# A change to a kernel

A Trainium2 kernel in raw Bass. Each change is traced through the code before it is run; then its result is given, and at the end why.

## The inputs

The reference program's inputs, by name, type and shape:

~~~text
x: float32 [8, 256, 512]
ctx_2048: float32 [8, 256, 512]
L0_attn_Wq: float32 [2048, 512]
L0_attn_bq: float32 [2048]
L0_attn_Wk: float32 [512, 512]
L0_attn_bk: float32 [512]
L0_attn_Wv: float32 [512, 512]
L0_attn_bv: float32 [512]
L0_attn_Wo: float32 [512, 2048]
L0_xattn_ssm_kernel: float32 [32, 512]
L0_xattn_D: float32 [32]
L0_ffn_gate_w: float32 [1408, 512]
L0_ffn_up_w: float32 [1408, 512]
L0_ffn_down_w: float32 [512, 1408]
L0_ffn_gate_s: float32 [1408]
L0_ffn_up_s: float32 [1408]
L0_ffn_down_s: float32 [512]
L1_attn_Wqkv: float32 [512, 1536]
L1_attn_q_ln_scale: float32 [512]
L1_attn_k_ln_scale: float32 [512]
L1_attn_out_W: float32 [512, 512]
L1_xattn_gamma: float32 []
L1_ffn_Wr: float32 [512, 8]
L1_ffn_br: float32 [8]
L1_ffn_Wd: float32 [8, 512, 16]
L1_ffn_bd: float32 [8, 16]
L1_ffn_Wu: float32 [8, 16, 512]
L1_ffn_bu: float32 [8, 512]
~~~

## The kernel

This version passes the check below. Parts that the changes do not touch are left out, as marked.

~~~python
from contextlib import ExitStack
import concourse.bass as bass
from concourse import mybir
P = 128
B, S, D = 8, 256, 512
# ... lines 6 to 11 stand in the diff
ACT = mybir.ActivationFunctionType
AX = mybir.AxisListType
class Core:
# ... lines 15 to 20 stand in the diff
    def sem(self, name):
        self.sems.append(self.nc.alloc_semaphore(name=name))
        return self.sems[-1]
    def clear(self):
        self.nc.clear_and_free_semaphores(self.sems)
        self.nc.all_engine_barrier()
        self.sems = []
def ints(x):
    return isinstance(x, int)
def rows(dram, b):
    return dram[bass.ds(b * S, S), :].rearrange("(t p) d -> p t d", p=P)
# ... lines 32 to 34 left out
def over_batches(eng, body, tail=None):
# ... lines 36 to 42 left out
def three_pass(pe, out, whi, wlo, xhi, xlo, start, stop):
    pe.matmul(out, whi, xhi, start=start, stop=False)
# ... lines 45 to 63 stand in the diff
            act.wait_ge(self.loaded[n % self.depth], 16 * (n // self.depth + 1))
            act.activation(self.pieces[n][1], self.buf(n), ACT.Copy).then_inc(self.hi_done, 1)
    def take_lo(self, dve, start, end):
# ... lines 67 to 84 stand in the diff
    def load(self, sp, b, u):
        sp.dma_start(self.x[u][:], rows(self.src, b)).then_inc(self.loaded[u], 16)
    def wait_loaded(self, eng, b, u):
        eng.wait_ge(self.loaded[u], 16 * (b // 2) + 16 if ints(b) else 8 * (b - u) + 16)
    def turn(self, pe, b, u, halves=(0, 1)):
        self.wait_loaded(pe, b, u)
        for r in halves:
            wait_from(pe, self.lo_done, 2 * b + r)
# ... lines 93 to 97 left out
            last.then_inc(self.turned, 1)
    def round_hi(self, act, b, u, halves=(0, 1)):
        for r in halves:
            act.wait_ge(self.turned, 2 * b + r + 1)
            act.activation(self.hi[u][:, 2 * r:2 * r + 2, :], self.bank[:], ACT.Copy).then_inc(self.hi_done, 1)
    def take_lo(self, dve, b, u, halves=(0, 1)):
        for r in halves:
            dve.wait_ge(self.hi_done, 2 * b + r + 1)
            dve.tensor_tensor(self.lo[u][:, 2 * r:2 * r + 2, :], self.bank[:],
                              self.hi[u][:, 2 * r:2 * r + 2, :], ALU.subtract).then_inc(self.lo_done, 1)
    def wait_ready(self, pe, b):
        pe.wait_ge(self.lo_done, 2 * b + 2)
class Norm:
    def __init__(self, core, ctx, name, dst):
        nc = core.nc
        self.core, self.dst = core, dst
        sb = lambda n, s: ctx.enter_context(nc.sbuf_tensor(f"{name}_{n}", s, F32))
# ... lines 115 to 125 left out
        self.stored = core.sem(f"{name}_stored")
# ... lines 127 to 146 left out
    def wait_stored(self, eng, b):
        wait_from(eng, self.stored, 16 * b)
# ... lines 149 to 158 stand in the diff
            pool.memset(core.minus_half[:], -0.5).then_inc(made, 1)
            pool.memset(core.eps[:], EPS).then_inc(made, 1)
            pool.wait_ge(zeroed, 1)
            pool.affine_select(out=core.ident[:], in_=core.ident[:], compare_op=ALU.not_equal, fill=1.0,
                               base=0, pattern=[[-1, P]], channel_multiplier=1).then_inc(made, 1)
# ... lines 164 to 170 stand in the diff
        pb = lambda n, s: ctx.enter_context(nc.psum_tensor(n, s, F32))
# ... lines 172 to 181 stand in the diff
        v1 = sb("v1", [P, T, KVH, HD + 1])
        k_ps = [pb(f"k_ps{t}", [P, W]) for t in range(T)]
        v_ps = [pb(f"v_ps{t}", [P, W]) for t in range(T)]
# ... lines 185 to 188 left out
        v_done, kv_done = core.sem("v_done"), core.sem("kv_done")
# ... lines 190 to 196 stand in the diff
                xt.load(sp, 1, 1)
                def next_loads(b, u):
                    sp.wait_ge(xt.turned, 2 * b - 2)
                    xt.load(sp, b, u)
# ... lines 201 to 210 stand in the diff
                        out = kv[:, bass.ds(b, 1), 2 * j:2 * j + 2, :].rearrange("p a g n -> p (a g) n")
                        act.activation(out, kv_ps[j][:, :, 0:HD + 1], ACT.Copy).then_inc(kv_done, 1)
                def body(b, u, first, last):
# ... lines 214 to 220 left out
                    if not last:
                        xt.round_hi(act, b + 1, 1 - u, [1])
                over_batches(act, body, lambda b, u: copy_kv(b - 1))
            @block.vector
# ... lines 225 to 231 stand in the diff
                        dve.wait_ge(k_mm, T * b + t + 1)
# ... lines 233 to 242 left out
                    for t in range(T):
# ... lines 244 to 246 left out
                        dve.tensor_tensor(v1[:, t, :, 0:HD], v_ps[t][:].rearrange("p (g e) -> p g e", g=KVH),
                                          bv_row[:].rearrange("p (g e) -> p g e", g=KVH), ALU.add).then_inc(v_done, 1)
                over_batches(dve, body)
            @block.tensor
            def _(pe):
# ... lines 252 to 271 left out
                    last.then_inc(kv_mm, 1)
# ... lines 273 to 290 stand in the diff
        sb = lambda n, s, dt=F32: ctx.enter_context(nc.sbuf_tensor(n, s, dt))
# ... lines 292 to 303 stand in the diff
        at = sb("at", [P, T, 2 * HD])
# ... lines 305 to 314 left out
        def steps(b, first):
            for p in range(NP):
                yield p, ([(b, p - 1)] if p else [] if first else [(b - 1, NP - 1)]), \
                    ([(b, p - 2)] if p >= 2 else [] if first else [(b - 1, NP - 2 + p)])
# ... lines 319 to 325 stand in the diff
                split.load(sp, 4)
                def body(b, u, first, last):
                    norm.store(sp, b)
                    if not last and not (ints(b) and b >= B - 2):
                        xt.load(sp, b + 2, u)
                body(0, 0, True, False)
                with sp.Fori(0, (B - 4) // 2) as i:
                    body(2 * i + 1, 1, False, False)
# ... lines 334 to 339 stand in the diff
            def _(pool):
                def body(b, u, first, last):
                    norm.power(pool, b)
                over_batches(pool, body)
# ... lines 344 to 377 left out
            def _(dve):
# ... lines 379 to 383 left out
                def reciprocals(b, p):
# ... lines 385 to 387 left out
                    for t in range(T):
                        dve.tensor_scalar(rn[:, t, :], a_ps[t][:, :, HD], EPS0, None, ALU.add).then_inc(dn_done, 1)
# ... lines 390 to 434 left out
            def _(pe):
                xt.turn(pe, 0, 0)
                def project_q(b, u, p):
                    n = NP * b + p
                    wait_from(pe, sq_done, 2 * n - 2)
                    for h in range(2):
                        cols = slice((2 * p + h) * HD, (2 * p + h + 1) * HD)
# ... lines 442 to 477 left out
                def body(b, u, first, last):
                    xt.wait_ready(pe, b)
                    for p, now, before in steps(b, first):
                        if first:
                            pe.wait_ge(split.lo_done, 2 * p + 2)
# ... lines 483 to 505 left out
def over(eng, n, body, tail=None):
# ... lines 507 to 509 left out
        body(2 * i + 2, 0, False, False)
# ... lines 511 to 536 stand in the diff
            "kpad_zeroed", "kern_loaded", "d_added", "kpad_stored"))
        def copy(eng, n, dst, do):
            def body(b, u, first, last):
                for r in range(2):
                    eng.wait_ge(turned[n], 2 * b + r + 1)
                    out = dst[:, 2 * r:2 * r + 2, :, bass.ds(b, 1)].rearrange("p k s b -> p k (s b)")
                    do(out, ps[n][u][r][:]).then_inc(copied[n], 1)
            over_batches(eng, body)
        with nc.Block() as block:
            @block.sync
            def _(sp):
                sp.wait_ge(kpad_zeroed, 1)
                sp.dma_start(kpad[:, PAD:PAD + D], kernel).then_inc(kern_loaded, 16)
# ... lines 550 to 555 stand in the diff
                sp.wait_ge(d_added, 1)
                sp.dma_start(padded, kpad[:]).then_inc(kpad_stored, 16)
                sp.wait_ge(kpad_stored, 16)
            @block.gpsimd
            def _(pool):
                pool.memset(kpad[:], 0.0).then_inc(kpad_zeroed, 1)
            @block.scalar
            def _(act):
                copy(act, "c", ct, lambda out, in_: act.activation(out, in_, ACT.Copy))
            @block.vector
            def _(dve):
                dve.wait_ge(kern_loaded, 32)
                dve.tensor_tensor(kpad[:, PAD:PAD + 1], kpad[:, PAD:PAD + 1], dcol[:], ALU.add).then_inc(d_added, 1)
                copy(dve, "q", qt, lambda out, in_: dve.tensor_copy(out, in_))
            @block.tensor
            def _(pe):
                def body(b, u, first, last):
                    for n in "cq":
                        pe.wait_ge(loaded[n][u], 16 * (b // 2) + 16 if ints(b) else 8 * (b - u) + 16)
                        wait_from(pe, copied[n], 2 * b - 2)
                        for r in range(2):
# ... lines 577 to 581 left out
                            last_mm.then_inc(turned[n], 1)
                over_batches(pe, body)
def l0_conv_heads(core, ct, qt, ot, padded):
    nc = core.nc
    with ExitStack() as ctx:
        sb = lambda n, s, dt=F32: ctx.enter_context(nc.sbuf_tensor(n, s, dt))
# ... lines 588 to 596 left out
        with nc.Block() as block:
            @block.sync
            def _(sp):
                def body(h, u, first, last):
                    wait_from(sp, conv_mm, h - 1)
                    row = padded[bass.ds(h, 1), 1:1 + D]
                    windows = bass.AP(tensor=row.tensor, offset=row.offset, ap=[[1, P], [1, D]])
                    sp.dma_start(toep[u][:], windows).then_inc(toep_loaded[u], 16)
                over(sp, HC, body)
# ... lines 606 to 618 left out
                def body(h, u, first, last):
                    if not last:
                        products(h + 1, 1 - u)
                    if not first:
                        fold(h - 1, 1 - u)
# ... lines 624 to 632 left out
                def body(h, u, first, last):
                    if not last:
                        squares(h + 1, 1 - u)
                    wait_from(act, pr_done, h - 1)
                    act.wait_ge(conv_mm, h + 1)
                    for lb in range(LB):
                        act.activation(ys[u][:, lb, :], yp[u][:, lb, 0:NCOL], ACT.Copy).then_inc(ys_done, 1)
                over(act, HC, body)
            @block.vector
            def _(dve):
                def terms(h, u):
                    dve.wait_ge(ys_done, LB * h + LB)
                    wait_from(dve, ot_done, h - 1)
                    for d in range(HI):
                        yd = ys[u][:, :, OFF[d]:OFF[d] + RUN[d]]
                        for e, r in ((0, d), (d, HI - d)):
# ... lines 649 to 651 left out
                            lo = (d - e) * B
# ... lines 653 to 661 left out
                def body(h, u, first, last):
                    terms(h, u)
                    if not first:
                        sums(h - 1, 1 - u)
                over(dve, HC, body, lambda h, u: sums(h - 1, 1 - u))
            @block.tensor
            def _(pe):
                def body(h, u, first, last):
                    pe.wait_ge(cc_done, h + 1)
                    pe.wait_ge(sq_done, h + 1)
                    pe.wait_ge(toep_loaded[u], 16 * (h // 2) + 16 if ints(h) else 8 * (h - u) + 16)
                    wait_from(pe, ys_done, LB * h - LB)
                    for lo in range(LB):
                        for li in range(lo + 1):
                            last_mm = pe.matmul(yp[u][:, lo, 0:NCOL], toep[u][:, (lo - li) * P:(lo - li + 1) * P],
# ... lines 677 to 683 stand in the diff
        ps = [[ctx.enter_context(nc.psum_tensor(f"ot_ps{u}{t}", [P, D], F32)) for t in range(T)] for u in range(2)]
        norms = [Norm(core, ctx, f"n2{u}", y) for u in range(2)]
        loaded = [core.sem(f"xr_loaded{b}") for b in range(B)]
        turned = core.sem("ot_turned")
        with nc.Block() as block:
            @block.sync
# ... lines 690 to 697 stand in the diff
            def _(pool):
                for b in range(B):
                    norms[b % 2].power(pool, b // 2)
            @block.tensor
            def _(pe):
                for b in range(B):
                    if b >= 2:
                        pe.wait_ge(norms[b % 2].added, T * (b // 2))
# ... lines 706 to 709 left out
                    last.then_inc(turned, 1)
            @block.vector
            def _(dve):
                for b in range(B):
                    norm = norms[b % 2]
                    dve.wait_ge(turned, b + 1)
                    dve.wait_ge(loaded[b], 16)
# ... lines 717 to 720 left out
                    if b >= 1:
                        norms[1 - b % 2].apply(dve, (b - 1) // 2, xr[b - 1])
# ... lines 723 to 729 stand in the diff
        pb = lambda n, s: ctx.enter_context(nc.psum_tensor(n, s, F32))
# ... lines 731 to 744 stand in the diff
        hm = [sb(f"hm{j}", [P, S]) for j in range(2)]
# ... lines 746 to 752 left out
        def before(b, j, first):
            return [(b, j - 1)] if j else [] if first else [(b - 1, NJ - 1)]
# ... lines 755 to 766 stand in the diff
                    norm.store(sp, b)
                    if not last:
                        xt.load(sp, b + 2, u)
                body(0, 0, True, False)
                with sp.Fori(0, (B - 4) // 2) as i:
                    body(2 * i + 1, 1, False, False)
# ... lines 773 to 778 stand in the diff
            def _(pool):
                over_batches(pool, lambda b, u, first, last: norm.power(pool, b))
# ... lines 781 to 801 left out
            def _(dve):
# ... lines 803 to 805 left out
                def finish(b, u):
                    dve.wait_ge(d_mm, NJ * b + NJ)
# ... lines 808 to 837 left out
            def _(pe):
                xt.turn(pe, 0, 0)
                def gate_up(b, u, j):
                    n, v = NJ * b + j, (u + j) % 2
                    wait_from(pe, hm_done, n - 1)
                    cols = slice(j * P, (j + 1) * P)
# ... lines 844 to 858 left out
                def body(b, u, first, last):
                    xt.wait_ready(pe, b)
                    for j in range(NJ):
                        if first:
                            pe.wait_ge(split.lo_done, 3 * j + 3)
# ... lines 864 to 868 left out
                over_batches(pe, body, lambda b, u: down(b - 1, 1 - u, NJ - 1))
H1, HD1 = 16, 32
# ... lines 871 to 888 stand in the diff
# ... lines 889 to 914 left out
        rows_loaded, set_up, mask_zeroed, xr_loaded = s("rows_loaded"), s("set_up"), s("mask_zeroed"), s("xr_loaded")
# ... lines 916 to 938 left out
# ... lines 939 to 949 stand in the diff
                    sp.dma_start(norm.r[:], rows(x, b)).then_inc(xr_loaded, 16)
                residual(0)
                sp.wait_ge(xt.turned, 2)
                xt.load(sp, 2, 0)
                def body(b, u, more):
                    if more:
                        sp.wait_ge(xt.turned, 2 * b + 4)
                        xt.load(sp, b + 3, 1 - u)
                    if not (ints(b) and b == 0):
                        norm.store(sp, b - 1)
                        sp.wait_ge(norm.stored, 16 * b)
                        residual(b)
                body(0, 0, True)
                with sp.Fori(0, (B - 4) // 2) as i:
                    body(2 * i + 1, 1, True)
# ... lines 965 to 970 stand in the diff
# ... lines 971 to 1015 left out
# ... lines 1016 to 1022 stand in the diff
# ... lines 1023 to 1086 left out
            def _(dve):
# ... lines 1088 to 1112 left out
                def scores(b, u, g):
                    n, i = NG * b + g, g % 2
                    m_ = mask[:].unsqueeze(1).to_broadcast([P, GH, P])
                    for t, p, part in ((0, p0[i], slice(0, P)), (1, p1[i], slice(P, S))):
# ... lines 1117 to 1119 left out
                        dve.tensor_tensor(p[:, :, part], s_ps[0][:], m_, ALU.add).then_inc(s_free[0], 1)
# ... lines 1121 to 1143 left out
                def residual(b):
                    dve.wait_ge(xr_loaded, 16 * b + 16)
                    for t in range(T):
                        dve.wait_ge(o_mm, T * b + t + 1)
                        dve.tensor_tensor(norm.r[:, t, :], p_ps[t][:], norm.r[:, t, :], ALU.add)\
                           .then_inc(p_free[t], 1)
                def statistics(b, count):
                    norm.statistics(dve, b, [(p_free[t], count) for t in range(T)])
                def body(b, u, first, last):
                    for g in range(NG):
# ... lines 1154 to 1169 left out
                        if g == 3 and not first:
                            residual(b - 1)
                        if g == 3 and last:
# ... lines 1173 to 1179 stand in the diff
                    turned_k(0, 0, t)
                xt.take_lo(dve, 1, 1)
# ... lines 1182 to 1190 left out
            def _(pe):
# ... lines 1192 to 1235 left out
                def turn_p(b, g):
                    n, i = NG * b + g, g % 2
                    for m in range(3):
# ... lines 1239 to 1241 left out
                        for h in range(GH):
                            src = p0[i][:, h, :] if m == 0 else p1[i][:, h, (m - 1) * P:m * P]
# ... lines 1244 to 1289 left out
                xt.wait_ready(pe, 0)
# ... lines 1291 to 1297 stand in the diff
                xt.turn(pe, 1, 1)
# ... lines 1299 to 1306 left out
XSCALE = CX ** -0.5
# ... lines 1308 to 1320 stand in the diff
        qs = [sb(f"qs{u}", [P, T, HT, D], F32R) for u in range(2)]
# ... lines 1322 to 1332 left out
        t_ps = [pb(f"e_t_ps{i}", [P, LB, P]) for i in range(2)]
# ... lines 1334 to 1340 stand in the diff
        scale_set, x_scaled = s("scale_set"), s("x_scaled")
# ... lines 1342 to 1360 left out
        def in_buffer(eng, sems, b, u):
            eng.wait_ge(sems[u], 16 * (b // 2) + 16 if ints(b) else 8 * (b - u) + 16)
        def take_lo(eng, b, u, n):
            hi, done, lo, src, mine = (("xh", xh_done, "xl", xs, xl_done) if n == "xl"
                                       else ("ch", ch_done, "cl", cs, cl_done))
            eng.wait_ge(done, b + 1)
            eng.tensor_tensor(parts[lo][:], src[u][:], parts[hi][:], ALU.subtract).then_inc(mine, 1)
        with nc.Block() as block:
            @block.sync
# ... lines 1370 to 1376 stand in the diff
                    sp.wait_ge(cl_done, b + 1)
                    for j in range(HT):
                        for dst, hi, lo, plan in ((qs, "xh", "xl", "hlhl"), (ks, "ch", "cl", "hhll")):
                            for r, part in enumerate(plan):
                                src = parts[hi if part == "h" else lo]
                                sp.dma_start(dst[u][r * CX:(r + 1) * CX, :, j, :].bitcast(F32),
                                             src[j * CX:(j + 1) * CX, :, :].bitcast(F32)).then_inc(stacked[j], 16)
                def residual(b, u):
                    wait_from(sp, o_done, T * (b - 1))
                    sp.dma_start(xr[u][:], rows(x, b)).then_inc(r_loaded[u], 16)
# ... lines 1387 to 1403 left out
                with sp.Fori(0, (B - 4) // 2) as i:
                    body(2 * i + 1, 1, True)
# ... lines 1406 to 1411 stand in the diff
            def _(pool):
# ... lines 1413 to 1416 left out
                def body(b, u, first, last):
                    if not last:
                        scale_x(b + 1, 1 - u)
                        take_lo(pool, b + 1, 1 - u, "cl")
                        take_lo(pool, b + 1, 1 - u, "xl")
                    if not first:
                        norm.power(pool, b - 1)
# ... lines 1424 to 1429 left out
            def _(act):
                act.wait_ge(g_loaded, 16)
                def round_hi(b, u, n):
                    loaded, done, src = (x_loaded, xh_done, xs) if n == "xh" else (c_loaded, ch_done, cs)
# ... lines 1434 to 1439 left out
                    act.activation(parts[n][:], src[u][:], ACT.Copy).then_inc(done, 1)
# ... lines 1441 to 1541 left out
            def _(pe):
# ... lines 1543 to 1546 left out
                def turn_context(b, u, r):
                    in_buffer(pe, c_loaded, b, u)
                    m_bank()
                    for k in range(2):
                        for t in range(T):
                            cols = slice((2 * r + k) * P, (2 * r + k + 1) * P)
# ... lines 1553 to 1610 left out
                def tail(b, u):
# ... lines 1612 to 1615 left out
                    for part in range(PARTS):
                        values(b - 1, 1 - u, 1, part)
# ... lines 1618 to 1624 stand in the diff
        pb = lambda n, s: ctx.enter_context(nc.psum_tensor(n, s, F32))
        norm = Norm(core, ctx, "n6", y)
        wrd = sb("wrd", [P, KT, E + E * R])
# ... lines 1628 to 1634 stand in the diff
        largest = sb("f_largest", [P, T])
# ... lines 1636 to 1646 left out
        h_ps = [pb(f"f_h_ps{u}", [P, T, E + E * R]) for u in range(2)]
# ... lines 1648 to 1654 stand in the diff
        lh_done, largest_done = s("lh_done"), s("largest_done")
# ... lines 1656 to 1658 left out
        with nc.Block() as block:
            @block.sync
            def _(sp):
                def load(b, u):
# ... lines 1663 to 1669 stand in the diff
                sp.dma_start(bias[:, 0, 0:E], br.partition_broadcast(P)).then_inc(w_loaded, 16)
                sp.dma_start(bias[:, 0, E:], bd.partition_broadcast(P)).then_inc(w_loaded, 16)
                load(1, 1)
                sp.dma_start(wu[:], wup).then_inc(w_loaded, 16)
                sp.wait_ge(zeroed, 1)
                sp.dma_start(bup[0:E, :], bu).then_inc(w_loaded, 16)
                residual(0, 0)
# ... lines 1677 to 1695 stand in the diff
                pool.memset(w[:], 0.0).then_inc(prepared, 1)
                pool.memset(bup[:], 0.0).then_inc(zeroed, 1)
                pool.iota(numbers[:, 0, 0, :], pattern=[[1, E]], base=0, channel_multiplier=0,
                          allow_small_or_imprecise_dtypes=True).then_inc(prepared, 1)
                over_batches(pool, lambda b, u, first, last: norm.power(pool, b))
            @block.scalar
            def _(act):
                def turned(b, u):
# ... lines 1704 to 1716 left out
                def body(b, u, first, last):
                    if not last:
                        turned(b + 1, 1 - u)
                    if not first:
                        hidden(b - 1, 1 - u)
                    exponential(b)
# ... lines 1723 to 1725 left out
            def _(dve):
# ... lines 1727 to 1777 left out
                def residual(b, u):
# ... lines 1779 to 1785 left out
                def body(b, u, first, second):
                    shift(b, u)
                    if not first and not second:
                        norm.apply(dve, b - 2)
                    route(b)
                    if not first:
                        residual(b - 1, 1 - u)
# ... lines 1793 to 1806 left out
            def _(pe):
                def turn_x(b, u):
                    pe.wait_ge(x_loaded[u], 16 * (b // 2) + 16 if ints(b) else 8 * (b - u) + 16)
# ... lines 1810 to 1856 left out
def decoder(nc, x, ctx, ctx_rev, wqT, bq, wkT, bk, wvT, bv, woT, ssm_kernel, d_skip, gateT, upT, downT, gate_s,
            up_s, down_s, wqkv, q_scale, k_scale, wout, gamma, wr, br, wdn, bd, wup, bu, out):
    with ExitStack() as stack:
# ... lines 1860 to 1875 stand in the diff
# ... lines 1876 to 1881 left out
    def turned(a):
# ... lines 1883 to 1907 left out
~~~

## The check

Each version is built for the chip and then run in the instruction-level simulator with its race detector on. The run must end, and the outputs must be finite and agree with the reference within bounds. A version can fail by a data race, a semaphore race, a deadlock, NaN or inf, wrong values, a read of memory that it has not written, or a refusal by the build. The simulator fills memory that was never written with NaN and refuses most reads of bytes that still belong to an earlier tile. The race detector takes semaphore waits and drains, with what follows from them, as order. Queue order serves between TensorE's matmuls and transposes, except in the row-tile case below; on another engine it does not order a compute instruction's write after an earlier compute instruction's read, whatever the distance. It also counts as data races, when nothing orders them, two engines on one PSUM bank and 32-partition quadrant, reads included; two matmuls from different row tiles of one tiling mode into one bank and quadrant; and two Pool instructions in which different Q7 cores both read or both write the same 16 partitions, the cores being counted from each operand's start partition. A wait on an engine's compute instruction covers its earlier compute instructions. Most reads of SBUF or PSUM bytes last written under another tensor's name are refused, padding included.

## Change 1, to the kernel above

~~~diff
--- before.py
+++ after.py
@@ -6,6 +6,7 @@
 T = S // P
 KT = D // P
 EPS = 1e-5
+RING = 3 * 2 * D
 F32 = mybir.dt.float32
 F32R = mybir.dt.float32r
 ALU = mybir.AluOpType
@@ -15,6 +16,8 @@
     def __init__(self, nc, ctx):
         self.nc = nc
         self.sems = []
+        self.x0 = ctx.enter_context(nc.sbuf_tensor("x0", [P, T, D], F32))
+        self.ring = ctx.enter_context(nc.sbuf_tensor("ring", [P, RING], F32))
         self.ident = ctx.enter_context(nc.sbuf_tensor("ident", [P, P], F32))
         self.minus_half = ctx.enter_context(nc.sbuf_tensor("minus_half", [P, T], F32))
         self.eps = ctx.enter_context(nc.sbuf_tensor("eps", [P, T], F32))
@@ -45,19 +48,14 @@
     pe.matmul(out, whi, xlo, start=False, stop=False)
     return pe.matmul(out, wlo, xhi, start=False, stop=stop)
 class Split:
-    def __init__(self, core, ctx, name, pieces, size, depth):
-        self.pieces, self.depth = pieces, depth
-        self.stage = [ctx.enter_context(core.nc.sbuf_tensor(f"{name}_stage{i}", [P, size], F32)) for i in range(depth)]
-        self.loaded = [core.sem(f"{name}_loaded{i}") for i in range(depth)]
+    def __init__(self, core, name, ahead, parts):
+        self.pieces = [(dram, hi, lo) for dram, (hi, lo) in zip(ahead.weights, parts, strict=True)]
+        self.buf, self.depth, self.loaded = ahead.buf, ahead.depth, ahead.loaded
         self.hi_done = core.sem(f"{name}_hi_done")
         self.lo_done = core.sem(f"{name}_lo_done")
-    def buf(self, n):
-        _, blocks, width = self.pieces[n][1].shape
-        return self.stage[n % self.depth][:, 0:blocks * width].rearrange("p (a n) -> p a n", a=blocks)
     def load(self, sp, start=0, end=None):
-        for n in range(start, end or len(self.pieces)):
-            if n >= self.depth:
-                sp.wait_ge(self.lo_done, n - self.depth + 1)
+        for n in range(max(start, self.depth), end or len(self.pieces)):
+            sp.wait_ge(self.lo_done, n - self.depth + 1)
             sp.dma_start(self.buf(n), self.pieces[n][0]).then_inc(self.loaded[n % self.depth], 16)
     def round_hi(self, act, start, end):
         for n in range(start, end):
@@ -67,18 +65,32 @@
         for n in range(start, end):
             dve.wait_ge(self.hi_done, n + 1)
             dve.tensor_tensor(self.pieces[n][2], self.buf(n), self.pieces[n][1], ALU.subtract).then_inc(self.lo_done, 1)
+class Ahead:
+    def __init__(self, core, name, src, weights=(), size=RING):
+        self.core, self.src, self.weights, self.size, self.depth = core, src, weights, size, RING // size
+        self.x_loaded = core.nc.alloc_semaphore(name=f"{name}_x_loaded0")
+        self.loaded = [core.nc.alloc_semaphore(name=f"{name}_w_loaded{i}") for i in range(self.depth if weights else 0)]
+    def buf(self, n):
+        _, blocks, width = self.weights[n].shape
+        start = n % self.depth * self.size
+        return self.core.ring[:, start:start + blocks * width].rearrange("p (a n) -> p a n", a=blocks)
+    def load_x(self, sp):
+        sp.dma_start(self.core.x0[:], rows(self.src, 0)).then_inc(self.x_loaded, 16)
+    def load_weights(self, sp):
+        for n in range(min(self.depth, len(self.weights))):
+            sp.dma_start(self.buf(n), self.weights[n]).then_inc(self.loaded[n], 16)
 def blocks_of(dram, first, count, cols):
     return dram[first * P:(first + count) * P, cols].rearrange("(a p) n -> p a n", p=P)
 class Transposed:
-    def __init__(self, core, ctx, name, src):
+    def __init__(self, core, ctx, name, src, ahead):
         nc = core.nc
         self.core, self.src = core, src
         sb = lambda n, s, dt: ctx.enter_context(nc.sbuf_tensor(f"{name}_{n}", s, dt))
-        self.x = [sb(f"x{u}", [P, T, D], F32) for u in range(2)]
+        self.x = [core.x0, sb("x1", [P, T, D], F32)]
         self.hi = [sb(f"xt_hi{u}", [P, KT, S], F32R) for u in range(2)]
         self.lo = [sb(f"xt_lo{u}", [P, KT, S], F32R) for u in range(2)]
         self.bank = ctx.enter_context(nc.psum_tensor(f"{name}_xt_psum", [P, 2, S], F32))
-        self.loaded = [core.sem(f"{name}_x_loaded{u}") for u in range(2)]
+        self.loaded = [ahead.x_loaded, core.sem(f"{name}_x_loaded1")]
         self.turned = core.sem(f"{name}_x_turned")
         self.hi_done = core.sem(f"{name}_xt_hi_done")
         self.lo_done = core.sem(f"{name}_xt_lo_done")
@@ -149,10 +161,14 @@
     def store(self, sp, b, row=None, r=None):
         sp.wait_ge(self.y_done, T * b + T)
         sp.dma_start(rows(self.dst, b if row is None else row), (r or self.r)[:]).then_inc(self.stored, 16)
-def constants(core):
+def constants(core, after):
     nc = core.nc
     zeroed, made = core.sem("ident_zeroed"), core.sem("constants_made")
     with nc.Block() as block:
+        @block.sync
+        def _(sp):
+            after.load_x(sp)
+            after.load_weights(sp)
         @block.gpsimd
         def _(pool):
             pool.memset(core.ident[:], 0.0).then_inc(zeroed, 1)
@@ -164,7 +180,12 @@
             pool.wait_ge(made, 3)
 H0, KVH, HD = 16, 4, 128
 EPS0 = 1e-6
-def l0_keys_values(core, kv, x, wkT, bk, wvT, bv):
+def kv_weights(wkT, wvT):
+    return [blocks_of(src, k, 2, slice(0, KVH * HD)) for src in (wkT, wvT) for k in (0, 2)]
+def qo_weights(wqT, woT):
+    return [piece for p in range(H0 // 2) for piece in (
+        blocks_of(wqT, 0, KT, slice(2 * p * HD, (2 * p + 2) * HD)), blocks_of(woT, 2 * p, 2, slice(0, D)))]
+def l0_keys_values(core, ahead, after, kv, x, bk, bv):
     nc = core.nc
     with ExitStack() as ctx:
         sb = lambda n, s, dt=F32: ctx.enter_context(nc.sbuf_tensor(n, s, dt))
@@ -172,10 +193,8 @@
         W = KVH * HD
         wk = [sb(f"wk_{x}", [P, KT, W], F32R) for x in ("hi", "lo")]
         wv = [sb(f"wv_{x}", [P, KT, W], F32R) for x in ("hi", "lo")]
-        pieces = [(blocks_of(src, k, 2, slice(0, W)), w[0][:, k:k + 2, :], w[1][:, k:k + 2, :])
-                  for src, w in ((wkT, wk), (wvT, wv)) for k in (0, 2)]
-        split = Split(core, ctx, "wkv", pieces, 2 * W, len(pieces))
-        xt = Transposed(core, ctx, "a1", x)
+        split = Split(core, "wkv", ahead, [(w[0][:, k:k + 2, :], w[1][:, k:k + 2, :]) for w in (wk, wv) for k in (0, 2)])
+        xt = Transposed(core, ctx, "a1", x, ahead)
         bk_row, bv_row = sb("bk_row", [P, W]), sb("bv_row", [P, W])
         kb = sb("kb", [P, T, W])
         sk = sb("sk", [P, T, W])
@@ -190,7 +209,6 @@
         with nc.Block() as block:
             @block.sync
             def _(sp):
-                xt.load(sp, 0, 0)
                 split.load(sp)
                 sp.dma_start(bk_row[:], bk.partition_broadcast(P)).then_inc(bias_loaded, 16)
                 sp.dma_start(bv_row[:], bv.partition_broadcast(P)).then_inc(bias_loaded, 16)
@@ -201,10 +219,14 @@
                 with sp.Fori(1, B // 2) as i:
                     next_loads(2 * i, 0)
                     next_loads(2 * i + 1, 1)
+                sp.wait_ge(xt.turned, 2 * B - 2)
+                after.load_x(sp)
+                sp.wait_ge(split.lo_done, len(split.pieces))
+                after.load_weights(sp)
             @block.scalar
             def _(act):
                 xt.round_hi(act, 0, 0)
-                split.round_hi(act, 0, len(pieces))
+                split.round_hi(act, 0, len(split.pieces))
                 def copy_kv(b):
                     act.wait_ge(kv_mm, b + 1)
                     for j in range(2):
@@ -225,7 +247,7 @@
             def _(dve):
                 dve.memset(v1[:, :, :, HD:HD + 1], 1.0).then_inc(ones_set, 1)
                 xt.take_lo(dve, 0, 0)
-                split.take_lo(dve, 0, len(pieces))
+                split.take_lo(dve, 0, len(split.pieces))
                 dve.wait_ge(bias_loaded, 32)
                 def body(b, u, first, last):
                     for t in range(T):
@@ -273,18 +295,18 @@
                 def body(b, u, first, last):
                     xt.wait_ready(pe, b)
                     if first:
-                        pe.wait_ge(split.lo_done, len(pieces) // 2)
+                        pe.wait_ge(split.lo_done, len(split.pieces) // 2)
                     project(wk, k_ps, k_mm, kb_done, b, u)
                     if not first:
                         products(b - 1)
                     if first:
-                        pe.wait_ge(split.lo_done, len(pieces))
+                        pe.wait_ge(split.lo_done, len(split.pieces))
                     for t in range(T):
                         if not last:
                             xt.turn(pe, b + 1, 1 - u, [t])
                         project(wv, v_ps, v_mm, v_done, b, u, [t])
                 over_batches(pe, body, lambda b, u: products(b - 1))
-def l0_attention(core, kv, x, y, wqT, bq, woT):
+def l0_attention(core, ahead, after, kv, x, y, bq):
     nc = core.nc
     NP = H0 // 2
     with ExitStack() as ctx:
@@ -292,12 +314,9 @@
         pb = lambda n, s: ctx.enter_context(nc.psum_tensor(n, s, F32))
         wq = [sb(f"wq_{x}", [P, KT, H0 * HD], F32R) for x in ("hi", "lo")]
         wo = [sb(f"wo_{x}", [P, H0, D], F32R) for x in ("hi", "lo")]
-        pieces = [q_or_o for p in range(NP) for q_or_o in (
-            (blocks_of(wqT, 0, KT, slice(2 * p * HD, (2 * p + 2) * HD)),
-             wq[0][:, :, 2 * p * HD:(2 * p + 2) * HD], wq[1][:, :, 2 * p * HD:(2 * p + 2) * HD]),
-            (blocks_of(woT, 2 * p, 2, slice(0, D)), wo[0][:, 2 * p:2 * p + 2, :], wo[1][:, 2 * p:2 * p + 2, :]))]
-        split = Split(core, ctx, "wqo", pieces, 2 * D, 3)
-        xt = Transposed(core, ctx, "a2", x)
+        split = Split(core, "wqo", ahead, [part for p in range(NP) for part in (
+            [w[:, :, 2 * p * HD:(2 * p + 2) * HD] for w in wq], [w[:, 2 * p:2 * p + 2, :] for w in wo])])
+        xt = Transposed(core, ctx, "a2", x, ahead)
         norm = Norm(core, ctx, "n1", y)
         bq_col, bq1 = sb("bq_col", [P, H0]), sb("bq1", [P, H0])
         ex = [sb(f"ex{j}", [P, 2, S]) for j in range(2)]
@@ -319,7 +338,6 @@
         with nc.Block() as block:
             @block.sync
             def _(sp):
-                xt.load(sp, 0, 0)
                 sp.dma_start(bq_col[:], bq).then_inc(bq_loaded, 16)
                 split.load(sp, 0, 4)
                 xt.load(sp, 1, 1)
@@ -334,6 +352,9 @@
                     body(2 * i + 2, 0, False, False)
                 body(B - 3, 1, False, False)
                 body(B - 2, 0, False, True)
+                sp.wait_ge(norm.stored, 16)
+                after.load_x(sp)
+                after.load_weights(sp)
                 body(B - 1, 1, False, True)
                 sp.wait_ge(norm.stored, 16 * B)
             @block.gpsimd
@@ -511,26 +532,26 @@
     body(n - 1, 1, False, True)
     if tail:
         tail(n, 0)
-def l0_convolution(core, x, ctx_rev, y, kernel, dskip, padded):
+def l0_convolution(core, ahead, after, x, ctx_rev, y, kernel, dskip, padded):
     nc = core.nc
     with ExitStack() as ctx:
         sb = lambda n, s, dt=F32: ctx.enter_context(nc.sbuf_tensor(n, s, dt))
         ct = sb("ct", [P, LB, S, B])
         qt = sb("qt", [P, LB, S, B])
         ot = sb("ot", [P, B, LB, S])
-        l0_conv_turn(core, x, ctx_rev, ct, qt, kernel, dskip, padded)
+        l0_conv_turn(core, ahead, x, ctx_rev, ct, qt, kernel, dskip, padded)
         l0_conv_heads(core, ct, qt, ot, padded)
-        l0_conv_norm(core, x, ot, y)
-def l0_conv_turn(core, x, ctx_rev, ct, qt, kernel, dskip, padded):
+        l0_conv_norm(core, after, x, ot, y)
+def l0_conv_turn(core, ahead, x, ctx_rev, ct, qt, kernel, dskip, padded):
     nc = core.nc
     with ExitStack() as ctx:
         sb = lambda n, s, dt=F32: ctx.enter_context(nc.sbuf_tensor(n, s, dt))
         kpad = sb("kpad", [HC, PAD + D])
         dcol = sb("dcol", [HC, 1])
-        src = {"c": [sb(f"c_tok{u}", [P, T, D]) for u in range(2)], "q": [sb(f"q_tok{u}", [P, T, D]) for u in range(2)]}
+        src = {"c": [sb(f"c_tok{u}", [P, T, D]) for u in range(2)], "q": [core.x0, sb("q_tok1", [P, T, D])]}
         ps = {n: [[ctx.enter_context(nc.psum_tensor(f"{n}_turn_ps{u}{r}", [P, 2, S], F32)) for r in range(2)]
                   for u in range(2)] for n in "cq"}
-        loaded = {n: [core.sem(f"{n}_tok_loaded{u}") for u in range(2)] for n in "cq"}
+        loaded = {"c": [core.sem(f"c_tok_loaded{u}") for u in range(2)], "q": [ahead.x_loaded, core.sem("q_tok_loaded1")]}
         turned = {n: core.sem(f"{n}_tok_turned") for n in "cq"}
         copied = {n: core.sem(f"{n}_t_copied") for n in "cq"}
         kpad_zeroed, kern_loaded, d_added, kpad_stored = (core.sem(n) for n in (
@@ -550,6 +571,8 @@
                 sp.dma_start(dcol[:], dskip).then_inc(kern_loaded, 16)
                 def body(b, u, first, last):
                     for n, dram in (("c", ctx_rev), ("q", x)):
+                        if first and n == "q":
+                            continue
                         wait_from(sp, turned[n], 2 * b - 2)
                         sp.dma_start(src[n][u][:], rows(dram, b)).then_inc(loaded[n][u], 16)
                 over_batches(sp, body)
@@ -677,7 +700,7 @@
                                                 cc[u][:, li, :], start=(li == 0), stop=(li == lo))
                     last_mm.then_inc(conv_mm, 1)
                 over(pe, HC, body)
-def l0_conv_norm(core, x, ot, y):
+def l0_conv_norm(core, after, x, ot, y):
     nc = core.nc
     with ExitStack() as ctx:
         xr = [ctx.enter_context(nc.sbuf_tensor(f"xr{b}", [P, T, D], F32)) for b in range(B)]
@@ -690,8 +713,12 @@
             def _(sp):
                 for b in range(B):
                     sp.dma_start(xr[b][:], rows(x, b)).then_inc(loaded[b], 16)
+                after.load_weights(sp)
                 for b in range(B):
                     norms[b % 2].store(sp, b // 2, b, xr[b])
+                    if b == 1:
+                        sp.wait_ge(norms[0].stored, 16)
+                        after.load_x(sp)
                 for norm in norms:
                     sp.wait_ge(norm.stored, 16 * (B // 2))
             @block.gpsimd
@@ -723,7 +750,11 @@
                 norms[(B - 1) % 2].apply(dve, (B - 1) // 2, xr[B - 1])
 INTER = 1408
 NJ = INTER // P
-def l0_feed_forward(core, x, y, gateT, upT, downT, gs, us, ds):
+def ffn_weights(gateT, upT, downT):
+    return [piece for j in range(NJ) for piece in (
+        blocks_of(gateT, 0, KT, slice(j * P, (j + 1) * P)), blocks_of(upT, 0, KT, slice(j * P, (j + 1) * P)),
+        blocks_of(downT, j, 1, slice(0, D)))]
+def l0_feed_forward(core, ahead, after, x, y, gs, us, ds):
     nc = core.nc
     with ExitStack() as ctx:
         sb = lambda n, s, dt=F32: ctx.enter_context(nc.sbuf_tensor(n, s, dt))
@@ -731,14 +762,10 @@
         wg = [sb(f"wg_{x}", [P, KT, INTER], F32R) for x in ("hi", "lo")]
         wu = [sb(f"wu_{x}", [P, KT, INTER], F32R) for x in ("hi", "lo")]
         wd = [sb(f"wd_{x}", [P, NJ, D], F32R) for x in ("hi", "lo")]
-        pieces = []
-        for j in range(NJ):
-            cols = slice(j * P, (j + 1) * P)
-            pieces += [(blocks_of(gateT, 0, KT, cols), wg[0][:, :, cols], wg[1][:, :, cols]),
-                       (blocks_of(upT, 0, KT, cols), wu[0][:, :, cols], wu[1][:, :, cols]),
-                       (blocks_of(downT, j, 1, slice(0, D)), wd[0][:, j:j + 1, :], wd[1][:, j:j + 1, :])]
-        split = Split(core, ctx, "wgud", pieces, D, 6)
-        xt = Transposed(core, ctx, "c", x)
+        split = Split(core, "wgud", ahead, [part for j in range(NJ) for part in (
+            [w[:, :, j * P:(j + 1) * P] for w in wg], [w[:, :, j * P:(j + 1) * P] for w in wu],
+            [w[:, j:j + 1, :] for w in wd])])
+        xt = Transposed(core, ctx, "c", x, ahead)
         norm = Norm(core, ctx, "n3", y)
         gs_col, us_col, ds_row = sb("gs_col", [P, NJ]), sb("us_col", [P, NJ]), sb("ds_row", [P, D])
         sg = [sb(f"sg{j}", [P, S]) for j in range(2)]
@@ -755,12 +782,10 @@
         with nc.Block() as block:
             @block.sync
             def _(sp):
-                xt.load(sp, 0, 0)
-                split.load(sp, 0, 3)
                 sp.dma_start(gs_col[:], gs).then_inc(scales_loaded, 16)
                 sp.dma_start(us_col[:], us).then_inc(scales_loaded, 16)
                 sp.dma_start(ds_row[:], ds.partition_broadcast(P)).then_inc(scales_loaded, 16)
-                split.load(sp, 3, 12)
+                split.load(sp, 0, 12)
                 xt.load(sp, 1, 1)
                 split.load(sp, 12)
                 def body(b, u, first, last):
@@ -773,6 +798,9 @@
                     body(2 * i + 2, 0, False, False)
                 body(B - 3, 1, False, False)
                 body(B - 2, 0, False, True)
+                sp.wait_ge(norm.stored, 16)
+                after.load_x(sp)
+                after.load_weights(sp)
                 body(B - 1, 1, False, True)
                 sp.wait_ge(norm.stored, 16 * B)
             @block.gpsimd
@@ -871,18 +899,19 @@
 NG, GH = 4, 4
 EPS1 = 1e-6
 NEG = -1e30
-def l1_attention(core, x, y, wqkv, q_scale, k_scale, wout):
+def qkvo_weights(wqkv, wout):
+    return [blocks_of(wqkv, k, 2, slice(i * D, (i + 1) * D)) for i in range(3) for k in (0, 2)] + \
+        [blocks_of(wout, k, 2, slice(0, D)) for k in (0, 2)]
+def l1_attention(core, ahead, after, x, y, q_scale, k_scale):
     nc = core.nc
     with ExitStack() as ctx:
         sb = lambda n, s, dt=F32: ctx.enter_context(nc.sbuf_tensor(n, s, dt))
         pb = lambda n, s: ctx.enter_context(nc.psum_tensor(n, s, F32))
         w = [sb(f"wqkv_{x}", [P, KT, 3, D], F32R) for x in ("hi", "lo")]
         wo = [sb(f"wout_{x}", [P, KT, D], F32R) for x in ("hi", "lo")]
-        pieces = [(blocks_of(wqkv, k, 2, slice(i * D, (i + 1) * D)), w[0][:, k:k + 2, i, :], w[1][:, k:k + 2, i, :])
-                  for i in range(3) for k in (0, 2)]
-        pieces += [(blocks_of(wout, k, 2, slice(0, D)), wo[0][:, k:k + 2, :], wo[1][:, k:k + 2, :]) for k in (0, 2)]
-        split = Split(core, ctx, "wqkvo", pieces, 2 * D, 3)
-        xt = Transposed(core, ctx, "d", x)
+        split = Split(core, "wqkvo", ahead, [[part[:, k:k + 2, i, :] for part in w] for i in range(3) for k in (0, 2)]
+                      + [[part[:, k:k + 2, :] for part in wo] for k in (0, 2)])
+        xt = Transposed(core, ctx, "d", x, ahead)
         norm = Norm(core, ctx, "n4", y)
         qs_row, ks_row = sb("qs_row", [P, D]), sb("ks_row", [P, D])
         mask = sb("mask", [P, P])
@@ -939,11 +968,9 @@
         with nc.Block() as block:
             @block.sync
             def _(sp):
-                xt.load(sp, 0, 0)
-                split.load(sp, 0, 2)
                 sp.dma_start(qs_row[:], q_scale.partition_broadcast(P)).then_inc(rows_loaded, 16)
                 sp.dma_start(ks_row[:], k_scale.partition_broadcast(P)).then_inc(rows_loaded, 16)
-                split.load(sp, 2, 4)
+                split.load(sp, 0, 4)
                 xt.load(sp, 1, 1)
                 split.load(sp, 4)
                 def residual(b):
@@ -965,6 +992,7 @@
                     body(2 * i + 2, 0, True)
                 for b in range(B - 3, B):
                     body(b, b % 2, False)
+                after.load_x(sp)
                 norm.store(sp, B - 1)
                 sp.wait_ge(norm.stored, 16 * B)
             @block.gpsimd
@@ -1016,7 +1044,7 @@
             @block.scalar
             def _(act):
                 xt.round_hi(act, 0, 0)
-                split.round_hi(act, 0, len(pieces))
+                split.round_hi(act, 0, len(split.pieces))
                 def keys(b, u, t, base):
                     n = T * b + t
                     act.wait_ge(rstd_done, n + 1)
@@ -1173,7 +1201,7 @@
                             statistics(b - 1, p_count(b, False) + 1)
                             norm.apply(dve, b - 1)
                 centre(0, 0, 0)
-                split.take_lo(dve, 4, len(pieces))
+                split.take_lo(dve, 4, len(split.pieces))
                 centre(0, 0, 1)
                 dve.wait_ge(set_up, 2)
                 for t in range(T):
@@ -1291,7 +1319,7 @@
                 for unit in range(6):
                     pe.wait_ge(split.lo_done, (2, 4, 4, 4, 6, 6)[unit])
                     project(0, 0, unit)
-                pe.wait_ge(split.lo_done, len(pieces))
+                pe.wait_ge(split.lo_done, len(split.pieces))
                 for t in range(T):
                     turn_q(0, 0, t, 0)
                     turn_k(0, 0, t)
@@ -1308,13 +1336,13 @@
 NQ = D // P
 STEPS = HX * NQ // 2
 HALF = STEPS // 2
-def l1_cross(core, x, ctx_in, y, gamma):
+def l1_cross(core, ahead, after, x, ctx_in, y, gamma):
     nc = core.nc
     with ExitStack() as ctx:
         sb = lambda n, s, dt=F32: ctx.enter_context(nc.sbuf_tensor(n, s, dt))
         pb = lambda n, s: ctx.enter_context(nc.psum_tensor(n, s, F32))
         norm = Norm(core, ctx, "n5", y)
-        xs = [sb(f"e_x{u}", [P, T, D]) for u in range(2)]
+        xs = [core.x0, sb("e_x1", [P, T, D])]
         xr = [sb(f"e_xr{u}", [P, T, D]) for u in range(2)]
         cs = [sb(f"e_c{u}", [P, T, D]) for u in range(2)]
         parts = {n: sb(f"e_{n}", [P, T, D], F32R) for n in ("xh", "xl", "ch", "cl")}
@@ -1334,7 +1362,7 @@
         v_ps = pb("e_v_ps", [P, D])
         m_ps = pb("e_m_ps", [P, D])
         s = lambda n: core.sem("e_" + n)
-        x_loaded, c_loaded, g_loaded = [s("x0"), s("x1")], [s("c0"), s("c1")], s("g_loaded")
+        x_loaded, c_loaded, g_loaded = [ahead.x_loaded, s("x1")], [s("c0"), s("c1")], s("g_loaded")
         xh_done, xl_done, ch_done, cl_done = s("xh_done"), s("xl_done"), s("ch_done"), s("cl_done")
         stacked = [s(f"stacked{j}") for j in range(HT)]
         r_loaded, o_scaled = [s("r_loaded0"), s("r_loaded1")], s("o_scaled")
@@ -1370,7 +1398,8 @@
             def _(sp):
                 sp.dma_start(gcol[:], gamma.partition_broadcast(P)).then_inc(g_loaded, 16)
                 def load(b, u):
-                    sp.dma_start(xs[u][:], rows(x, b)).then_inc(x_loaded[u], 16)
+                    if not (ints(b) and b == 0):
+                        sp.dma_start(xs[u][:], rows(x, b)).then_inc(x_loaded[u], 16)
                     sp.dma_start(cs[u][:], rows(ctx_in, b)).then_inc(c_loaded[u], 16)
                 def stack(b, u):
                     sp.wait_ge(xl_done, b + 1)
@@ -1406,6 +1435,7 @@
                     body(2 * i + 2, 0, True)
                 for b in range(B - 3, B):
                     body(b, b % 2, False)
+                after.load_x(sp)
                 norm.store(sp, B - 1)
                 sp.wait_ge(norm.stored, 16 * B)
             @block.gpsimd
@@ -1618,7 +1648,7 @@
                 over_batches(pe, body, tail)
 E, R, TOPK = 8, 16, 2
 BONUS = 3.0 * (1.0 - min(1 / 1250, 1.0))
-def l1_experts(core, x, y, wr, br, wdn, bd, wup, bu):
+def l1_experts(core, ahead, x, y, wr, br, wdn, bd, wup, bu):
     nc = core.nc
     with ExitStack() as ctx:
         sb = lambda n, s, dt=F32: ctx.enter_context(nc.sbuf_tensor(n, s, dt))
@@ -1628,7 +1658,7 @@
         wu, bup = sb("f_wu", [P, D]), sb("f_bu", [P, D])
         bias = sb("f_bias", [P, 1, E + E * R])
         numbers = sb("f_numbers", [P, 1, 1, E])
-        xs = [sb(f"f_x{u}", [P, T, D]) for u in range(2)]
+        xs = [core.x0, sb("f_x1", [P, T, D])]
         xr = [sb(f"f_xr{u}", [P, T, D]) for u in range(2)]
         xT = [sb(f"f_xT{u}", [P, KT, S]) for u in range(2)]
         lh = sb("f_lh", [P, T, E + E * R])
@@ -1648,7 +1678,7 @@
         t_ps = pb("f_t_ps", [P, 2, S])
         o_ps = [pb(f"f_o_ps{t}", [P, D]) for t in range(T)]
         s = lambda n: core.sem("f_" + n)
-        x_loaded, xr_loaded = [s("x0"), s("x1")], [s("xr0"), s("xr1")]
+        x_loaded, xr_loaded = [ahead.x_loaded, s("x1")], [s("xr0"), s("xr1")]
         w_loaded, prepared, zeroed = s("w_loaded"), s("prepared"), s("zeroed")
         x_turned, xT_done, h_mm, shifted, e_done = s("x_turned"), s("xT_done"), s("h_mm"), s("shifted"), s("e_done")
         hw_done, h_turned, hT_done, o_mm = s("hw_done"), s("h_turned"), s("hT_done"), s("o_mm")
@@ -1663,7 +1693,6 @@
                     sp.dma_start(xs[u][:], rows(x, b)).then_inc(x_loaded[u], 16)
                 def residual(b, u):
                     sp.dma_start(xr[u][:], rows(x, b)).then_inc(xr_loaded[u], 16)
-                load(0, 0)
                 with nc.allow_non_contiguous_dma(reason="rows of 8 router weights, once"):
                     sp.dma_start(wrd[:, :, 0:E], wr.rearrange("(k p) n -> p k n", p=P)).then_inc(w_loaded, 16)
                 sp.dma_start(wrd[:, :, E:], wdn.rearrange("(k p) n -> p k n", p=P)).then_inc(w_loaded, 16)
@@ -1677,19 +1706,21 @@
                 residual(1, 1)
                 sp.wait_ge(x_turned, 2)
                 load(2, 0)
-                def body(b, u, more, another):
+                def body(b, u, more):
                     if more:
                         sp.wait_ge(x_turned, 2 * b + 4)
                         load(b + 3, 1 - u)
-                    norm.store(sp, b)
-                    if another:
-                        residual(b + 2, u)
-                body(0, 0, True, True)
+                    if not (ints(b) and b == 0):
+                        norm.store(sp, b - 1)
+                        if not (ints(b) and b == B - 1):
+                            residual(b + 1, 1 - u)
+                body(0, 0, True)
                 with sp.Fori(0, (B - 4) // 2) as i:
-                    body(2 * i + 1, 1, True, True)
-                    body(2 * i + 2, 0, True, True)
+                    body(2 * i + 1, 1, True)
+                    body(2 * i + 2, 0, True)
                 for b in range(B - 3, B):
-                    body(b, b % 2, False, b < B - 2)
+                    body(b, b % 2, False)
+                norm.store(sp, B - 1)
                 sp.wait_ge(norm.stored, 16 * B)
             @block.gpsimd
             def _(pool):
@@ -1860,16 +1891,24 @@
         core = Core(nc, stack)
         between = [nc.dram_tensor(f"x_after_{i}", (B * S, D), F32, kind="Internal").ap() for i in range(1, 6)]
         padded = nc.dram_tensor("padded_kernels", (HC, PAD + D), F32, kind="Internal").ap()
-        constants(core)
+        to_kv = Ahead(core, "a1", x, kv_weights(wkT, wvT), 2 * D)
+        to_attention = Ahead(core, "a2", x, qo_weights(wqT, woT), 2 * D)
+        to_convolution = Ahead(core, "b", between[0])
+        to_feed_forward = Ahead(core, "c", between[1], ffn_weights(gateT, upT, downT), D)
+        to_causal = Ahead(core, "d", between[2], qkvo_weights(wqkv, wout), 2 * D)
+        to_cross = Ahead(core, "e", between[3])
+        to_experts = Ahead(core, "f", between[4])
+        constants(core, to_kv)
         with nc.sbuf_tensor("kv", [P, B, KVH, HD + 1], F32) as kv:
-            l0_keys_values(core, kv, x, wkT, bk, wvT, bv)
-            l0_attention(core, kv, x, between[0], wqT, bq, woT)
-        l0_convolution(core, between[0], ctx_rev, between[1], ssm_kernel, d_skip, padded)
-        l0_feed_forward(core, between[1], between[2], gateT, upT, downT, gate_s, up_s, down_s)
+            l0_keys_values(core, to_kv, to_attention, kv, x, bk, bv)
+            l0_attention(core, to_attention, to_convolution, kv, x, between[0], bq)
         core.clear()
-        l1_attention(core, between[2], between[3], wqkv, q_scale, k_scale, wout)
-        l1_cross(core, between[3], ctx, between[4], gamma)
-        l1_experts(core, between[4], out, wr, br, wdn, bd, wup, bu)
+        l0_convolution(core, to_convolution, to_feed_forward, between[0], ctx_rev, between[1], ssm_kernel, d_skip, padded)
+        l0_feed_forward(core, to_feed_forward, to_causal, between[1], between[2], gate_s, up_s, down_s)
+        core.clear()
+        l1_attention(core, to_causal, to_cross, between[2], between[3], q_scale, k_scale)
+        l1_cross(core, to_cross, to_experts, between[3], ctx, between[4], gamma)
+        l1_experts(core, to_experts, between[4], out, wr, br, wdn, bd, wup, bu)
 def kernel(x, ctx_2048, L0_attn_Wq, L0_attn_bq, L0_attn_Wk, L0_attn_bk, L0_attn_Wv, L0_attn_bv, L0_attn_Wo,
            L0_xattn_ssm_kernel, L0_xattn_D, L0_ffn_gate_w, L0_ffn_up_w, L0_ffn_down_w, L0_ffn_gate_s,
            L0_ffn_up_s, L0_ffn_down_s, L1_attn_Wqkv, L1_attn_q_ln_scale, L1_attn_k_ln_scale, L1_attn_out_W,
~~~

### Trace

**Step 1. Hunks in order.**
- `RING = 3 * 2 * D` = 3072 fp32, 12 KiB per partition.
- `Core`: persistent `x0` (4 KiB) and `ring`.
- `Split`: takes buffers, depth and `loaded` from an `Ahead`. `load` starts at `max(start, self.depth)`.
- New `Ahead`: semaphores outside `core.sems`, plus `load_x` and `load_weights`. `Transposed`: `x[0]` is `core.x0`, `loaded[0]` is `ahead.x_loaded`.
- `constants`: a SyncE block with the first loads.
- Keys/values: ring depth 3 where four stages stood. SyncE tail prefetches.
- Layer-0 attention: prefetch after `body(B - 2, ...)`.
- Convolution: `q` buffer 0 is `x0`, its first load skipped. The norm block prefetches weights and x.
- Feed-forward: depth 6, prefetch after `body(B - 2, ...)`.
- Layer-1 attention and cross: `after.load_x(sp)` before the last store. `xs[0]` is `x0` in cross.
- Experts: `load(0, 0)` gone, stores shifted by one batch.
- Decoder: seven `Ahead` objects, clears after attention and after feed-forward.

**Step 2. Do the piece lists still pair up?** The zip is strict. Keys/values: 2 sources × 2 = 4 against 4 parts, both ordered k then v, k in (0, 2). Attention: 8 × 2 = 16 against 16, q then o. Feed-forward: 11 × 3 = 33 against 33. Layer 1: 6 + 2 = 8 against 8, i outer and k inner on both sides. Each part holds two items, hi and lo. Slots: `[P,2,512]` and `[P,4,256]` are 1024 elements for size `2 * D`; `[P,4,128]` and `[P,1,512]` are 512 for size `D`. Three slots of 1024 or six of 512 end exactly at 3072.

**Step 3. Ring recycling within a phase.** For keys/values, pieces 0 to 2 come from `constants`. `split.load(sp)` handles n = 3: `sp.wait_ge(self.lo_done, 1)`, then slot 0 and `loaded[0]`. ScalarE waits 16 × (3 // 3 + 1) = 32 there. VectorE's subtraction waits `hi_done`, so `lo_done` 1 covers both readers. Can SyncE now block forever ahead of the bias loads and `xt.load(sp, 1, 1)`? VectorE reaches piece 0 after `xt.take_lo(dve, 0, 0)`, which needs only batch 0, and waits `bias_loaded` only after all pieces. Closed. Attention runs n = 3, then 4 to 15; feed-forward 6 to 11, then 12 to 32; layer 1 has n = 3, then 4 to 7. Each waits `lo_done` n − depth + 1.

**Step 4. Keys/values prefetch.** x0 holds even batches, the last being 6. Each half adds one to `turned`, so batch 6 ends at 14 = `2 * B - 2`, the value awaited. Batch 7 uses `x1`. The ring is overwritten after `sp.wait_ge(split.lo_done, len(split.pieces))`, value 4, covering all VectorE reads and, through `hi_done`, all ScalarE reads. New increments go to the attention object's own semaphores.

**Step 5. Layer-0 attention prefetch.** The sequence is `body(B - 2, 0, False, True)`, `sp.wait_ge(norm.stored, 16)`, `after.load_x(sp)`. Is x0 free? `norm.store(sp, 6)` waits `y_done` 14; that result descends from batch 6's transposes. Loop trips load b + 2 into the same buffer at exactly this point.

Could 16 on `stored` be met by parts of several stores? The Trainium skill's DMA page warns that two DMAs in flight on one semaphore can fill a count before the first has landed. Here every store reads the one buffer `self.r`, and `wait_stored` asks for `16 * b` before reuse; its call in this phase is not printed. With that guard store 6 is issued only after 96 increments, so store 0 has landed. The convolution has no weights, so `min(1, 0)` makes `load_weights` empty.

**Step 6. Convolution.** For batch 0 only `q` is skipped; `c` still loads. Batch 2 waits `turned` ≥ 2 and gives `x_loaded` 32, which PE expects. In the norm block, `after.load_weights(sp)` writes the ring, whose last readers were in attention, several blocks back. At b = 1, SyncE has issued one store on each of `norms[0]` and `norms[1]`; the first wait of 16 can only be row 0. `load_x` then reads `between[1]` row block 0. x0's last reader, the turn of batch 6, is in an earlier block. No cycle: the wait concerns a DMA already issued.

**Step 7. Feed-forward prefetch.** The position is the same as in attention. `body(5)` loads batch 7 into x1; after `body(6)` x0 is free by `y_done` 14. Ring: all 33 pieces are consumed in batch 0, so `y_done` for batch 6 follows them. `between[2]` row 0 is awaited through `stored`.

**Step 8. Layer-1 attention and cross.** In the former, `body(7)` runs `norm.store(sp, 6)` and `sp.wait_ge(norm.stored, 16 * b)` = 112, so store 0 has landed and batch 6 is finished before `load_x`. In cross, the closing `norm.store(sp, B - 1)` shows that bodies store one batch behind; the body itself is left out. Stores again share the single `norm.r`, so store 6 should follow store 0's landing, though the guarding line is hidden. x0's readers there, `scale_x`, `round_hi` and `take_lo`, are covered by `xl_done` waits in the stacking. The first load skips only x; `c` remains.

**Step 9. Experts' shifted stores.** `body(0)` loads batch 3. `body(1)` waits `x_turned` 6, loads 4, stores 0, and loads residual 2 into `xr[0]`. `body(4)` loads 7, stores 3, residual 5. `body(6)` stores 5, residual 7. `body(7)` stores 6 with no residual; then store 7. Batch b + 1 shares parity with the stored b − 1, whose `y_done` was awaited.

Deadlock? VectorE's `residual(b - 1)` in body b wants store b − 2, issued in SyncE's body b − 1 after `x_turned` 2b + 2, that is batch b turned. `shift(b)` precedes it and depends on that turn. The matching `norm.apply(dve, b - 2)` also precedes it. No cycle.

**Step 10. Clears.** The first clear comes after attention's block, whose SyncE ends with `sp.wait_ge(norm.stored, 16 * B)`. Only the convolution's x load may be in flight, and its semaphore is not in `core.sems`. The second clear likewise leaves the causal `Ahead` semaphores alone. These are allocated once: 7 for x and 3 + 3 + 6 + 3 for weights, 22. The skill gives 256 per core; group totals are not printed, but the first group shrank by two phases.

**Step 11. Space and names.** Attention, feed-forward and layer-1 attention exchange equal 12 KiB stages and 4 KiB x buffers. Keys/values drop 4 KiB. Convolution, cross and experts gain at least 12 KiB; their totals cannot be formed. `x0` and `ring` keep one tensor name throughout and are DMA-written before each read.

**Step 12. Weighing.** No printed line yields a fault. The riskiest access is the x0 prefetch from `between[...]` while later stores are outstanding; `sp.wait_ge(norm.stored, 16)` with the serialised use of `self.r` closes it. The remaining doubts are cross's hidden body, space in the phases that grew, and the semaphore total. The forecast is a pass.

Verdict before the run: it passes the check (chance of passing: 82 in 100).

### Result

The version passed the check.

## Why change 1 passed

A near version failed with a semaphore race:

~~~text
SemaphoreRace: SP (I-5174) waits for semaphore $149 n20_stored >= 16, which can be met by SP (I-5158) (incremented it to 16) and also by SP (I-5170) (incremented it to 64): on hardware the wait may pass after either.
~~~

From that version to this one:

~~~diff
--- before.py
+++ after.py
@@ -717,6 +717,7 @@
                 for b in range(B):
                     norms[b % 2].store(sp, b // 2, b, xr[b])
-                sp.wait_ge(norms[0].stored, 16)
-                after.load_x(sp)
+                    if b == 1:
+                        sp.wait_ge(norms[0].stored, 16)
+                        after.load_x(sp)
                 for norm in norms:
                     sp.wait_ge(norm.stored, 16 * (B // 2))
~~~

The easiest place to break is the prefetch of row 0 of the convolution's output inside `l0_conv_norm`. Each norm's `stored` semaphore takes four stores, B // 2 with B = 8, reaching 64. The stores read separate buffers `xr[b]`, so reuse of a single output buffer does not space them out.

In this version the wait stands under `if b == 1:`. SyncE has then issued one store on `norms[0]` and one on `norms[1]`. The next store on `norms[0]`, at b = 2, comes later in SyncE's own stream. Only row 0's store can therefore raise that semaphore to 16, and `after.load_x(sp)` reads landed data.

The near version put the same wait after the loop, with all four stores on `norms[0]` issued. Its message names exactly this: `n20_stored >= 16` "can be met by" the increment to 16 and by the one to 64. The rule comes from the message; the Trainium skill's DMA page supports it, warning that increments of several in-flight DMAs on one semaphore can fill a count before the earlier DMA has landed.

Attention and feed-forward keep a late `sp.wait_ge(norm.stored, 16)`. There every store reads `self.r`, likely spaced by `wait_stored`, whose calls are not printed; the run raised no race.

On a chip. No chip run of this version is shown, and a pass in the simulator leaves that open.

The trace in hindsight. The forecast was right. Step 6 decided it: at b = 1 one store per norm is issued, so 16 on `norms[0].stored` means row 0 only.

Step 12 is false for the convolution: it says `sp.wait_ge(norm.stored, 16)` "with the serialised use of `self.r` closes it", but those stores pass `xr[b]`; the position under `if b == 1:` closes that case.

The recounted numbers hold: 14 for `turned`, 96 and 112 for `stored`, 22 lasting semaphores, 3072 elements of ring.

Steps 5, 7 and 8 rest on unprinted `wait_stored` calls or cross's body; step 9 on the hidden experts `residual`. The pass settles in the simulator those orders; it also settles the space left open in step 11 and the semaphore total.

To carry over. When a prefetch waits for the first of several DMA stores on one semaphore, count the stores on it already issued at that point. Unless something orders the later ones after the first has landed, a wait of 16 does not identify the first store.
